# A change to a kernel

A Trainium2 kernel in raw Bass. Each change is traced through the code before it is run; then its result is given, and at the end why.

## The inputs

From the reference program:

~~~python
kernel_name = 'mk_prb_d1_jaxref_r4_9d34b8'
_drawn_inputs = setup_inputs
def setup_inputs(seed: int=0):
    np.random.seed(seed)
    _w = jnp.asarray
    def _L0_attn_setup():
        import jax, jax.numpy as jnp
        import numpy as np
        B, L, C, H, W = (4, 1024, 256, 16, 128)
        D = C // H
        STRIDE = W // 2
        def _local_attention(x, w_qkv, b_qkv, w_out, b_out):
            b, l, c = x.shape
            pad = -l % W
            x = jnp.pad(x, ((0, 0), (0, pad), (0, 0)))
            lp = l + pad
            qkv = (x @ w_qkv + b_qkv).reshape(b, lp, 3, H, D).transpose(2, 0, 3, 1, 4)
            q, k, v = (qkv[0], qkv[1], qkv[2])
            nw = (lp - W) // STRIDE + 1
            idx = jnp.arange(nw)[:, None] * STRIDE + jnp.arange(W)[None, :]
            qw = q[:, :, idx, :]
            kw = k[:, :, idx, :]
            vw = v[:, :, idx, :]
            scores = jnp.einsum('bhnqd,bhnkd->bhnqk', qw, kw) / jnp.sqrt(jnp.float32(D))
            probs = jax.nn.softmax(scores, axis=-1)
            ow = jnp.einsum('bhnqk,bhnkd->bhnqd', probs, vw)
            o = ow.transpose(0, 2, 3, 1, 4).reshape(b, nw * W, c)
            o = o @ w_out + b_out
            return o[:, :l, :]
        key = jax.random.key(seed)
        k0, k1, k2 = jax.random.split(key, 3)
        s = 0.02
        return {'x': jax.random.normal(k0, (B, L, C), jnp.float32), 'w_qkv': jax.random.normal(k1, (C, 3 * C), jnp.float32) * s, 'b_qkv': jnp.zeros((3 * C,), jnp.float32), 'w_out': jax.random.normal(k2, (C, C), jnp.float32) * s, 'b_out': jnp.zeros((C,), jnp.float32)}
    _L0_attn_in = _L0_attn_setup()
    def _L0_ffn_setup():
        import jax, jax.numpy as jnp
        import numpy as np
        TOP_K = 2
        key = jax.random.key(seed)
        k1, k2, k3, k4 = jax.random.split(key, 4)
        B, T, D, H, E = (2, 512, 256, 512, 8)
        x = jax.random.normal(k1, (B, T, D), dtype=jnp.float32)
        w12 = jax.random.normal(k2, (E, 2 * H, D), dtype=jnp.float32) * D ** (-0.5)
        w3 = jax.random.normal(k3, (E, D, H), dtype=jnp.float32) * H ** (-0.5)
        gate_w = jax.random.normal(k4, (E, D), dtype=jnp.float32) * D ** (-0.5)
        return {'x': x, 'w12': w12, 'w3': w3, 'gate_w': gate_w}
    _L0_ffn_in = _L0_ffn_setup()
    _d = {'L0_attn_x': _L0_attn_in['x'], 'L0_attn_w_qkv': _L0_attn_in['w_qkv'], 'L0_attn_b_qkv': _L0_attn_in['b_qkv'], 'L0_attn_w_out': _L0_attn_in['w_out'], 'L0_attn_b_out': _L0_attn_in['b_out'], 'L0_ffn_w12': _L0_ffn_in['w12'], 'L0_ffn_w3': _L0_ffn_in['w3'], 'L0_ffn_gate_w': _L0_ffn_in['gate_w']}
    _x0 = _d['L0_attn_x']
    _d['L0_attn_x'] = jax.random.normal(jax.random.fold_in(jax.random.key(seed), 1), (8, 512, 256), dtype=_x0.dtype)
    del _x0
    return _d
def setup_inputs(seed=0):
    import zlib
    import numpy as np
    out = dict(_drawn_inputs(seed))
    spreads = {'L0_attn_b_qkv': (0.0, 0.285), 'L0_attn_b_out': (0.0, 0.1)}
    factors = {'L0_attn_w_qkv': 7.014}
    for name, (base, spread) in spreads.items():
        noise = np.random.default_rng([zlib.crc32(name.encode()), seed]).standard_normal(out[name].shape)
        drawn = base * np.exp(spread * noise) if base else spread * noise
        out[name] = jnp.asarray(drawn.astype(out[name].dtype))
    for name, factor in factors.items():
        out[name] = (out[name] * factor).astype(out[name].dtype)
    return out
~~~

## The kernel

This version passes the check below. Parts that the changes do not touch are left out, as marked.

~~~python
from contextlib import ExitStack
import concourse.bass as bass
from concourse import mybir
F32 = mybir.dt.float32
BF16 = mybir.dt.bfloat16
F32R = mybir.dt.float32r
I32 = mybir.dt.int32
U32 = mybir.dt.uint32
ALU = mybir.AluOpType
ACT = mybir.ActivationFunctionType
AX_X = mybir.AxisListType.X
AX_XY = mybir.AxisListType.XY
P = 128
B, L, D = 8, 512, 256
NC_D = D // P
TB = L // P
NT = B * TB
H, HD = 16, 16
WIN, STRIDE = 128, 64
NWIN = L // WIN
SPAN = STRIDE * (NWIN - 1) + WIN
HH = H // 2
UNITS = 2 * NWIN
HQ = HH // 2
SCALE = float(HD) ** -0.5
E, FH = 8, 512
FC = FH // P
# ... lines 28 to 34 left out
EARLY = 4
FIRST_EXPERTS = 1
LATE = 6
LAST = B - 1
EXACT_UP = 4
DOWN_ORDER = (3, 0, 1, 2, 6, 7, 5, 4)
DOWN_AT = (0, 1, 4, 6, 8)
BY_DVE_ALONE = 2
EXTRA = 4
OWN = EXTRA + 1
LATER_AT = ((0, 1, 1, 2), (1, 1, 1, 2), (1, 1, 1, 2), (2, 2, 2, 0))
SCATTERS = (4,) + (5,) * 13 + (2,)
WU, WD = NC_D * 2 * FH, FC * D
WE = WU + WD
EPS = 1e-5
BANK = 512
FAR = -3.0e38
ROUND = 1.5 * 2.0 ** 23
GROUPS = ((0, 3), (3, 2), (5, 1))
NLEV = 6
STK = NLEV * HD
DEEP = STK + 2 * HH
BLOCKS = (0, 2, 1, 3)
CHUNKS = 4
NPART = 3
# ... lines 60 to 65 stand in the diff
    def add(self, k=1):
        self.n += k
        return self.n
    def now(self, less=0):
        return self.n - less
def wait_some(eng, sem, value):
    if not (isinstance(value, int) and value == 0):
        eng.wait_ge(sem, value)
def layer(nc, x, wqkv, bqk, bv, wout, bout, gate, wexp, out):
    with ExitStack() as ctx:
        def sb(name, shape, dt=F32):
            return ctx.enter_context(nc.sbuf_tensor(name, shape, dt))
        def shared(name, shape, dt):
            with nc.sbuf_tensor(name, shape, dt) as buffer:
                return buffer
        def sem(name):
            return ctx.enter_context(nc.semaphore(name))
        xs_dram = nc.dram_tensor("xs_scratch", (SLOT_TILES * P, ROW), F32, kind="Internal").ap()
        ys_dram = nc.dram_tensor("ys_scratch", (DUMP_ROW + PADS, D), F32, kind="Internal").ap()
        pd_dram = nc.dram_tensor("parts_scratch", (B, 2, 2, NLEV, P, SPAN), BF16, kind="Internal").ap()
        xt_dram = nc.dram_tensor("xt_scratch", (B, P, NC_D, SPAN), F32, kind="Internal").ap()
        rows_dram = nc.dram_tensor("rows_scratch", (EXTRA * L, D), F32, kind="Internal").ap()
# ... lines 88 to 96 left out
        stack = H * SPAN // 2
        DOWN_HIGH = shared_behind(stack, "DOWN_HIGH", [P, E, FC * D], F32R)
        QALL = sb("QS", [P, 2, H, SPAN], BF16)
        QS = QALL[0:STK]
        BETWEEN = sb("BETWEEN", [P, E * FC * D - 2 * stack])
        at = 3 * FC * D - stack
        XOUT = BETWEEN[:, at:at + 2 * TB * D].rearrange("p (b n d) -> p b n d", b=2, n=TB)
        DENS = BETWEEN[:, at + 2 * TB * D:at + (2 * TB + 1) * D]
        KS = sb("KS", [DEEP, 2, H, SPAN], BF16)[:, ::-1]
        HOT = sb("HOT", [DEEP, HH], BF16)[STK:DEEP]
        EJ = sb("EJ", [1, XS_TILES], I32)[:]
        XTS = shared("XTS", [P, 2, 2, NC_D, P], F32R)
        HTS = shared_behind(4 * D, "HTS", [P, 2, FC, P], F32R)
        WORK = sb("WORK", [P, 4928])
        VW = sb("VW", [P, NWIN, HH, 3 * HD])
        WQKV = sb("WQKV", [P, NC_D, 3 * D])
# ... lines 113 to 119 left out
        SMALL = sb("SMALL", [P, 4 + HH])
        BQK, MNEG = SMALL[:, 0:4], SMALL[:, 4:4 + HH]
        MH = sb("MH", [P, 2, 2 * HH], BF16)
# ... lines 123 to 125 left out
        nq = 4 * SPAN // 2
        PARTS = WORK[:, 0:NPART * nq].bitcast(BF16).rearrange("p (l k t) -> p l k t", l=NPART, k=4)
        at = NPART * nq
        REST = WORK[:, at:at + SPAN]
        at += SPAN
        XNT = WORK[:, at:at + NC_D * SPAN].rearrange("p (c t) -> p c t", c=NC_D)
        at += NC_D * SPAN
        PT = WORK[:, at:at + 4 * BANK].rearrange("p (r n) -> p r n", r=4)
        assert at + 4 * BANK <= 4928
        at = 0
        def work(n):
            nonlocal at
            at += n
            assert at <= 4928
            return WORK[:, at - n:at]
# ... lines 141 to 143 left out
        assert at <= NPART * nq + SPAN
        at = NPART * nq + 3 * SPAN + 2 * BANK
        HID = work(2 * FH).rearrange("p (b n) -> p b n", b=2)
        YS = (SIDE[:], OTS[:].rearrange("p c n -> p (c n)"))
        at = 0
        def temp(n, dt=F32):
            nonlocal at
            at += n
            assert at <= E * WE
            v = WALL[:, at - n:at]
            return v if dt == F32 else v.bitcast(dt)
        at = EARLY * WE
# ... lines 156 to 169 left out
        assert at <= LATE * WE
        at = LATE * WE
        OH1, OH2, RANK, SLOT, PICK = (temp(NT * E).rearrange("p (t e) -> p t e", e=E) for _ in range(5))
        TOT, INC, EXC, RMASK = (temp(NT * E) for _ in range(4))
# ... lines 174 to 190 left out
        spare = QALL[:, 1].rearrange("p h t -> p (h t)")[:, 0:2 * n].bitcast(F32)
# ... lines 192 to 195 left out
        def values_of(n):
            return VW[:, n].rearrange("p h (k d) -> p k h d", k=3)[:, 0:3:2]
        def values_in(bk):
            return bk.rearrange("p (k h d) -> p k h d", k=2, d=HD)
# ... lines 200 to 202 left out
        PS = ctx.enter_context(nc.psum_tensor("PS", [P, 8 * BANK], F32))
        def bank(k, n=1):
# ... lines 205 to 208 left out
        O_BANK, T_BANK, W_BANK, R_BANK = bank(4), bank(5), bank(6), bank(7)
        SHIFT_ROW = T_BANK[STK:DEEP, 0:P // 2].bitcast(BF16)
        TOK_BANK = (bank(5), bank(6))
        FIRST_BANK = (bank(2), bank(3), bank(0), bank(1))
        FIRST_VALUES = (bank(4), bank(7))
# ... lines 214 to 218 left out
        consts_in = sem("consts_in")
        consts_made = sem("consts_made")
        var_ready = sem("var_ready")
        std_ready = sem("std_ready")
        xn_ready = sem("xn_ready")
        tok_full, tok_free = sem("tok_full"), sem("tok_free")
        first_full = sem("first_full")
        values_taken = sem("values_taken")
        temps_done = sem("temps_done")
        xt_out = [None] + [sem(f"xt_out{b}") for b in range(1, B)]
        gates_full, gates_taken = sem("gates_full"), sem("gates_taken")
        xnt_in = sem("xnt_in")
        bv_ready = sem("bv_ready")
        hot_made = sem("hot_made")
        mask_ready = sem("mask_ready")
        ranks_full, ranks_taken = sem("ranks_full"), sem("ranks_taken")
        gap_ready = sem("gap_ready")
        e2_ready = sem("e2_ready")
        bases_ready = sem("bases_ready")
        early_done = sem("early_done")
        pads_ready, pads_out = sem("pads_ready"), sem("pads_out")
# ... lines 240 to 246 stand in the diff
        o_full, o_free = sem("o_full"), sem("o_free")
        sides_ready, recip_ready, turned_ready = sem("sides_ready"), sem("recip_ready"), sem("turned_ready")
        own_scaled, later_scaled = sem("own_scaled"), sem("later_scaled")
        own_ready, later_ready = sem("own_ready"), sem("later_ready")
        r_full, r_free = sem("r_full"), sem("r_free")
        part0_ready = sem("part0_ready")
        parts_ready = sem("parts_ready")
        parts_out = [sem(f"parts_out{blk}") for blk in range(4)]
        stack_in = [[sem(f"stack_in{par}_{half}") for half in range(2)] for par in range(2)]
        scored = sem("scored")
        weights_in = sem("weights_in")
        phase_done = sem("phase_done")
        y_stored = sem("y_stored")
        xs_in = [sem("xs_in0"), sem("xs_in1")]
        xt_full, xt_high, xt_free = sem("xt_full"), sem("xt_high"), sem("xt_free")
        rows_out = [sem(f"rows_out{b}") for b in range(EXTRA)]
        high_ready = [sem("high_ready0"), sem("high_ready1")]
        low_ready = [sem("low_ready0"), sem("low_ready1")]
        h1_full, silu_ready = sem("h1_full"), sem("silu_ready")
        h2_full, hid_done = sem("h2_full"), sem("hid_done")
        ht_full, ht_high, ht_free = sem("ht_full"), sem("ht_high"), sem("ht_free")
# ... lines 268 to 277 left out
        def counts():
            return {k: Count() for k in ("T", "W", "S", "ST", "O", "R", "PV", "NB", "QK")}
# ... lines 280 to 282 left out
        def weights_of(eng, j, half):
            at = eng.value_load(EJ[0:1, bass.ds(j, 1)], min_val=0, max_val=E - 1) * WE
            return WALL[:, bass.ds(at, 2 * NC_D * FH)].rearrange("p (c h n) -> p c h n", c=NC_D, h=2)[:, :, half, :]
# ... lines 286 to 294 left out
        def _(sp):
            xv = x.rearrange("(t p) d -> p t d", p=P)
            for g in range(4):
                sp.dma_start(XN[:, 8 * g:8 * g + 8, :], xv[:, 8 * g:8 * g + 8, :]).then_inc(x_in[g], 16)
            def store_xt(src):
                sp.wait_ge(tok_free, 2 * src + 2)
                sp.dma_start(xt_dram[src], XT[src][:, :, 0:SPAN]).then_inc(xt_out[src], 16)
            def outs(nb, half):
                for n in (2 * half, 2 * half + 1):
                    blk = BLOCKS[n]
                    sp.wait_ge(parts_ready, nb * 4 + n + 1)
                    to = pd_dram[nb, blk // 2, blk % 2].rearrange("l p t -> p l t")
                    if blk < 2:
                        for l, (row, rows) in enumerate(GROUPS):
                            sp.dma_start(to[:, row:row + rows, :],
                                         PARTS[:, l:l + 1, blk, :].to_broadcast([P, rows, SPAN])
                                         ).then_inc(parts_out[blk], 16)
                    else:
                        sp.dma_start(to[:, 0:NPART, :], PARTS[:, :, blk, :]).then_inc(parts_out[blk], 16)
            def backs(nb, par, half):
                for blk in BLOCKS[2 * half:2 * half + 2]:
                    of = pd_dram[nb, blk // 2, half].rearrange("l (d h) t -> (l d) (h t)", h=HH)
                    sp.wait_ge(parts_out[blk], PARTS_OUT[blk // 2] * (nb + 1))
                    stack = (QS, KS)[blk // 2][0:STK, par, half * HH:(half + 1) * HH]
                    if blk < 2:
                        sp.dma_start(stack, of).then_inc(stack_in[par][half], 16)
                    else:
                        for row, rows in GROUPS:
                            sp.dma_start(stack[HD * row:HD * (row + rows)], of[0:HD * rows]
                                         ).then_inc(stack_in[par][half], 16)
            outs(0, 0)
            outs(0, 1)
            backs(0, 0, 0)
            backs(0, 0, 1)
            store_xt(1)
            store_xt(2)
# ... lines 331 to 337 stand in the diff
            for src in range(4, B - 1):
                store_xt(src)
            store_xt(B - 1)
            for src in range(2, B):
                sp.wait_ge(xt_out[src], 16)
            rv = rows_dram.rearrange("(t p) d -> p t d", p=P)
            ov = out.rearrange("(t p) d -> p t d", p=P)
            def load_experts(first, last):
                for e in range(first, last):
                    n = WE // CHUNKS
                    for c in range(CHUNKS):
                        w = slice(e * WE + c * n, e * WE + (c + 1) * n)
                        sp.dma_start(WALL[:, w], wexp[:, w]).then_inc(weights_in if e < LATE else late_in, 16)
            yv = ys_dram[0:DUMP_ROW].rearrange("(k t p) d -> p t k d", k=2, p=P)
            def rest(b):
                t = slice(b * TB, (b + 1) * TB)
                sp.dma_start(XR[:, t, :], xv[:, t, :]).then_inc(rest_in[b], 16)
                for k in range(2):
                    sp.dma_start(YG[:, t, k, :], yv[:, t, k, :]).then_inc(rest_in[b], 16)
            def rows_back(b):
                t = slice(b * TB, (b + 1) * TB)
                sp.wait_ge(rows_out[b], 16)
                sp.dma_start(XN[:, t, :], rv[:, t, :]).then_inc(rows_in[b], 16)
                rest(b)
            def begin(b):
                if b:
                    sp.wait_ge(probs_ready, 2 * UNITS * b + 2)
# ... lines 365 to 367 left out
            def send(b):
                sp.wait_ge(r_free, b * NWIN + (NWIN + 1))
                t = slice(b * TB, (b + 1) * TB)
                sp.dma_start(ov[:, t, :], XN[:, t, :]).then_inc(out_done, 16)
            def keep(b):
                sp.wait_ge(r_free, (b + 1) * NWIN + 1)
                sp.dma_start(rv[:, b * TB:(b + 1) * TB, :], XOUT[:, b % 2]).then_inc(rows_out[b], 16)
            begin(0)
            load_experts(FIRST_EXPERTS, EARLY - 1)
            sp.wait_ge(early_done, 1)
            load_tokens(1)
            load_experts(EARLY - 1, LATE)
            for b in range(1, EXTRA):
# ... lines 381 to 383 left out
                if b == 2:
                    sp.wait_ge(temps_done, 1)
                    sp.wait_ge(pads_out, 16 * PAD_TILES)
                    load_experts(LATE, E)
            keep(EXTRA - 1)
            sp.wait_ge(firsts_out, 16 * NT)
            sp.wait_ge(seconds_out, 16 * NT)
            sp.wait_ge(pads_out, 16 * PAD_TILES)
            xsv = xs_dram.rearrange("(j p) d -> j p d", p=P)
            for j in range(XS_TILES):
                if j > 1:
                    sp.wait_ge(xt_full, j - 1)
                    sp.wait_ge(ids_taken, j - 1)
                sp.dma_start(XS[:, j % 2, :], xsv[min(j, SLOT_TILES - 1)]).then_inc(xs_in[j % 2], 16)
            sp.wait_ge(y_stored, 1)
            rows_back(0)
            sp.dma_start(KS[STK:DEEP, 1], KS[STK:DEEP, 0]).then_inc(hot_back, 16)
            def send_later(src):
                sp.wait_ge(later_ready, (src + 1) * TB)
                t = slice(src * TB, (src + 1) * TB)
                sp.dma_start(ov[:, t, :], XR[:, t, :]).then_inc(out_done, 16)
# ... lines 405 to 420 left out
            for n in range(NWIN):
                sp.wait_ge(r_free, LAST * NWIN + n + 2)
                t = LAST * TB + n
                sp.dma_start(ov[:, t, :], XN[:, t, :]).then_inc(out_done, 16)
            sp.wait_ge(out_done, 16 * (B - 1 + NWIN))
        @block.gpsimd
        def _(pool):
# ... lines 428 to 441 left out
            for part in range(2):
                one(pool.affine_select(out=HOT, in_=HOT, compare_op=ALU.not_equal, fill=1.0, base=-HH * part,
                                       pattern=[[-1, HH]], channel_multiplier=1))
# ... lines 445 to 473 left out
            def combine(t, first, ready):
# ... lines 475 to 477 left out
                pool.tensor_tensor(out=total, in0=total, in1=YG[:, t, 1, :], op=ALU.add).then_inc(ready, 1)
# ... lines 479 to 482 left out
            def later(i):
# ... lines 484 to 488 left out
                else:
                    pool.wait_ge(r_free, src * NWIN + n + 2)
                combine(i, XN[:, i, :], later_ready)
            def find_slots():
# ... lines 493 to 495 left out
                for k, one_hot in enumerate((OH1, OH2)):
# ... lines 497 to 503 left out
            def send(at, rows, done):
                pool.indirect_dma_start(xs_dram, bass.IndirectOffsetOnAxis(SLOTS[:, at:at + 1], 0),
                                        rows, None).then_inc(done, 16)
            def send_rows(n):
                for i in range(sent.now(), sent.add(n)):
                    if i < NT:
                        send(i, XROWS[:, i, :], firsts_out)
                    elif i < NT + PAD_TILES:
# ... lines 512 to 525 left out
            for w, n in enumerate(SCATTERS):
# ... lines 527 to 529 left out
            divide(EXTRA * NWIN - 1)
# ... lines 531 to 547 left out
            for b in range(EXTRA, B):
                for n in range(NWIN):
# ... lines 550 to 553 left out
                    if b * NWIN + n < B * NWIN - 1:
                        divide(b * NWIN + n)
            pool.wait_ge(sides_ready, 2 * B * NWIN)
            pool.wait_ge(r_full, B * NWIN - 1)
            for k in range(NC_D):
                pool.wait_ge(recip_ready, B * NWIN + k)
# ... lines 560 to 562 left out
        def _(act):
            c = counts()
            act.dma_start(WQKV[:], wqkv).then_inc(consts_in, 16)
# ... lines 566 to 572 left out
            act.sem_inc(o_free, 1)
            act.sem_inc(ht_free, 1)
            def take_sqrt(g):
                act.wait_ge(var_ready, g + 1)
                act.activation(STD[:, 8 * g:8 * g + 8], VAR[:, 8 * g:8 * g + 8], ACT.Sqrt).then_inc(std_ready, 1)
            def take_part(blk, bk, full, n):
                wait_some(act, parts_out[blk], PARTS_OUT[blk // 2] * ((c["NB"].add() - 1) // 4))
                act.wait_ge(full, n)
                act.activation(PARTS[:, 0, blk, :], bk[:, 0:SPAN], ACT.Identity,
                               bias=BQK[:, blk:blk + 1]).then_inc(part0_ready, 1)
            def load_expert(e):
                n = WE // CHUNKS
                for c in range(CHUNKS):
                    w = slice(e * WE + c * n, e * WE + (c + 1) * n)
                    act.dma_start(WALL[:, w], wexp[:, w]).then_inc(weights_in, 16)
            def hot_rows(par, half):
                act.activation(KS[STK:DEEP, par, half * HH:(half + 1) * HH, :],
                               HOT.unsqueeze(2).to_broadcast([2 * HH, HH, SPAN]), ACT.Copy).then_inc(hot_made, 1)
            act.wait_ge(consts_made, HOT_MADE)
            hot_rows(0, 0)
            take_sqrt(0)
            hot_rows(0, 1)
# ... lines 595 to 603 stand in the diff
            for i in range(NT // 2):
                if i % 3 == 0 and i // 3 < FIRST_EXPERTS:
                    act.wait_ge(x_in[3], 16)
                    load_expert(i // 3)
                b = 2 * i // TB
                act.wait_ge(tok_full, i + 1)
                act.activation(XT[b][:, :, i % 2 * 2 * P:(i % 2 + 1) * 2 * P],
                               TOK_BANK[i % 2].rearrange("p (c n) -> p c n", c=NC_D), ACT.Copy).then_inc(tok_free, 1)
                if i == 1:
# ... lines 613 to 620 stand in the diff
                if i % 2 == 0 and i >= 4:
                    take_gates(i // 2 - 2)
            take_gates(B - 2)
            take_gates(B - 1)
            def take_shift(par, u):
                n, half = u // 2, u % 2
                to = QALL[STK:DEEP, par, half * HH:(half + 1) * HH, n * STRIDE:n * STRIDE + WIN]
                act.wait_ge(t_full, c["T"].add())
                act.activation(to, SHIFT_ROW.unsqueeze(1).to_broadcast([2 * HH, HH, WIN]), ACT.Copy
                               ).then_inc(t_free, 1)
            def exps(u, q):
                act.wait_ge(st_full, c["ST"].add())
                act.activation(PT[:, 2 * (u % 2) + q, :], ST_BANK[q], ACT.Exp, scale=SCALE).then_inc(probs_ready, 1)
            def sides():
                n = c["O"].add()
                act.wait_ge(o_full, n)
                wait_some(act, turned_ready, n - 1)
                act.activation(SIDE[:], O_SUMS, ACT.Copy).then_inc(sides_ready, 1)
                act.activation(DENS, O_COUNTS, ACT.Copy).then_inc(sides_ready, 1)
                act.wait_ge(sides_ready, 2 * n)
                act.sem_inc(o_free, 1)
            def scale(t, src, ready):
                act.wait_ge(rest_in[src], 48)
                for k in range(2):
                    act.activation(YG[:, t, k, :], YG[:, t, k, :], ACT.Copy, scale=PW[:, k, t:t + 1]).then_inc(ready, 1)
            def batch(b):
                last = b == LAST
                for u in range(UNITS):
                    if not (last and u == UNITS - 1) and not (b == EXTRA and u == 0):
# ... lines 650 to 657 stand in the diff
                    if b >= OWN and u % 2 == 1:
                        scale(b * TB + u // 2, b, own_scaled)
                    if b == 0 and u == 1:
                        act.wait_ge(gap_ready, 2)
                        act.activation(E2, PA, ACT.Exp).then_inc(e2_ready, 1)
                    if u % 2 == 1:
                        if b == EXTRA and u == 1:
# ... lines 665 to 671 stand in the diff
            def bring_table(of):
                act.activation(PROBE, BQK[:, 0:1], of)
            bring_table(ACT.Exp)
            take_shift(0, 0)
            act.wait_ge(xt_out[1], 16)
            act.wait_ge(xt_out[2], 16)
            exps(0, 0)
            exps(0, 1)
            for stage in range(2):
                if stage == 0:
                    for b in range(EXTRA):
                        batch(b)
                    take_shift(EXTRA % 2, 1)
                else:
                    for b in range(EXTRA, B):
                        batch(b)
                    break
                def high_part(j, k, half, used=None):
                    weights = weights_of(act, j, half)
                    if used is not None:
                        act.wait_ge((h1_full, h2_full)[half], used)
                    act.activation(WS[:, 1 - k, half, 0], weights, ACT.Copy
# ... lines 694 to 697 left out
                act.wait_ge(probs_ready, c["ST"].now() + 2)
# ... lines 699 to 701 left out
                def take_ht(j):
                    act.wait_ge(ht_full, j + 1)
                    act.activation(HTS[:, 0], bank(6).rearrange("p (c n) -> p c n", c=FC), ACT.Copy
                                   ).then_inc(ht_high, 1)
                def take_exact_xt(j, k):
                    act.wait_ge(xt_full, j + 1)
                    act.activation(EXACT_XTS[:, k], bank(4 + k)[:, 0:D].rearrange("p (c n) -> p c n", c=NC_D),
                                   ACT.Copy).then_inc(xt_free, 1)
                def take_xt(j, k):
                    act.wait_ge(xt_full, j + 1)
                    act.activation(XTS[:, k, 0], bank(4 + k)[:, 0:D].rearrange("p (c n) -> p c n", c=NC_D),
                                   ACT.Copy).then_inc(xt_high, 1)
                def take_y(j, k, stored):
                    act.wait_ge(y_full, j + 1)
                    wait_some(act, y_out[k], 16 * stored)
                    act.activation(YS[k], bank(7)[:, 0:D], ACT.Copy).then_inc(ys_ready, 1)
                def high_down(n):
# ... lines 719 to 723 left out
                    if e == 5:
                        act.wait_ge(turned_ready, EXTRA * NWIN)
                    act.activation(DOWN_HIGH[:, e], WALL[:, e * WE + WU:(e + 1) * WE], ACT.Copy
# ... lines 727 to 771 left out
        def _(dve):
# ... lines 773 to 785 left out
            for s in (r_free, w_free, ys_ready):
# ... lines 787 to 790 left out
            def variance(g):
                lo, hi = 8 * g, 8 * g + 8
                dve.wait_ge(x_in[g], 16)
                for t in range(lo, hi):
                    dve.bn_stats(out=STAT[:, t, :], in_=XN[:, t, :]).then_inc(dve_step, 1)
                    step.add()
                dve.wait_ge(dve_step, step.now())
                me, mo = STAT[:, lo:hi, 1], STAT[:, lo:hi, 4]
                ve, vo = STAT[:, lo:hi, 2], STAT[:, lo:hi, 5]
                mean, var, dif, tmp = MEAN[:, lo:hi], VAR[:, lo:hi], DIF[:, lo:hi], TMP[:, lo:hi]
# ... lines 801 to 811 left out
            def normalise(g):
                lo, hi = 8 * g, 8 * g + 8
                rs, var, tmp = RS[:, lo:hi], VAR[:, lo:hi], TMP[:, lo:hi]
                dve.wait_ge(std_ready, g + 1)
                link(dve.reciprocal(out=rs, in_=STD[:, lo:hi]))
# ... lines 817 to 820 left out
                for t in range(lo, hi):
# ... lines 822 to 825 left out
            def split(n, first=False):
                blk = BLOCKS[n]
                wait_some(dve, parts_ready, c["QK"].now())
                dve.wait_ge(part0_ready, c["QK"].add())
                dve.wait_ge(*((first_full, n + 1) if first else (w_full, c["W"].add())))
                bk = FIRST_BANK[blk] if first else W_BANK
                rest = dve.scalar_tensor_tensor(out=REST, in0=bk[:, 0:SPAN], scalar=BQK[:, blk:blk + 1],
# ... lines 833 to 835 left out
                else:
                    rest.then_inc(w_free, 1)
                    dve.wait_ge(w_free, c["W"].now() + 1)
# ... lines 839 to 886 left out
            def pads():
                rows = INC.rearrange("p (e t) -> p e t", e=E)[:, :, NT - 1]
                before = EXC.rearrange("p (e t) -> p e t", e=E)[:, :, 0]
                link(tt(SIZE, rows, before, ALU.subtract))
# ... lines 891 to 910 left out
            def take_max():
                k = c["S"].now() % 2
                wait_some(dve, mh_ready, c["S"].now())
                dve.wait_ge(s_full, c["S"].add())
                red(MNEG, S_BANKS.rearrange("p (h k) -> p h k", k=WIN), ALU.max, negate=True).then_inc(s_free, 1)
                dve.wait_ge(s_free, c["S"].now())
                link(dve.tensor_copy(MH[:, k, 0:HH], MNEG))
                tt(MH[:, k, HH:2 * HH], MNEG, MH[:, k, 0:HH], ALU.subtract).then_inc(mh_ready, 1)
# ... lines 919 to 956 left out
            def batch(b, first=None):
                last = b == LAST
                pending = b and not ends(b - 1)
                for u in range(UNITS):
                    if not last and u < 4:
                        split(u)
                    if not (last and u >= UNITS - 3):
                        take_max()
                    if u in (2, 4, 6) or (u == 0 and pending):
                        invert()
                    if first == 0:
                        if u == 0:
                            route(1)
                        if u == 2:
                            take_ranks()
                            bases()
                            pads()
                        if u == 3:
                            experts_of_tiles()
                            shares()
                    if u == 1 and pending:
                        project(b - 1, NWIN - 1)
                    if last and u == UNITS - 1:
                        invert_last()
# ... lines 981 to 987 stand in the diff
                        for n in range(*DOWN_AT[0:2]):
                            low_down(n)
                    project(b, NWIN - 1)
            for stage in range(2):
                if stage == 0:
                    for b in range(EXTRA):
                        batch(b, first=b)
                else:
                    for b in range(EXTRA, B):
                        batch(b)
                    break
                dve.wait_ge(r_free, c["R"].now() + 1)
                def hidden(j, k):
                    dve.wait_ge(silu_ready, j + 3)
                    dve.wait_ge(h2_full, j + 1)
                    tt(HID[:, k, :], HID[:, k, :], bank(2 * k + 1), ALU.mult).then_inc(hid_done, 1)
                def low_xt(j, k):
                    dve.wait_ge(xt_high, j + 1 - EXACT_UP)
                    tt(XTS[:, k, 1], bank(4 + k)[:, 0:D].rearrange("p (c n) -> p c n", c=NC_D),
                       XTS[:, k, 0].bitcast(F32), ALU.subtract).then_inc(xt_free, 1)
                def low_ht(j):
# ... lines 1009 to 1026 left out
                    if j + 2 >= EXACT_UP:
                        low_xt(j + 2, k)
                        low_part(dve, j + 2, k, 1)
                with dve.Fori(EXACT_UP // 2, SLOT_TILES // 2) as i:
                    for k in range(2):
                        j = 2 * i + k
                        low_ht(j)
                        low_part(dve, j + 2, k, 0)
                        hidden(j + 1, 1 - k)
                        low_xt(j + 2, k)
                        low_part(dve, j + 2, k, 1)
                low_ht(SLOT_TILES - 1)
                dve.wait_ge(low_ready[1], XS_TILES - EXACT_UP)
                dve.sem_inc(phase_done, 1)
                dve.wait_ge(phase_done, 3)
        @block.tensor
        def _(pe):
            c = counts()
            def mm(o, a, b, start=True, stop=True):
                return pe.matmul(o, a, b, start=start, stop=stop)
            def project_block(o, blk, xt, full):
                for ch in range(NC_D):
# ... lines 1049 to 1056 stand in the diff
            def turn_pair(i):
                pe.wait_ge(xn_ready, 2 * i + 2)
                if i > 1:
                    pe.wait_ge(tok_free, i - 1)
                for ch in range(NC_D):
                    for k in range(2):
                        last = pe.transpose(TOK_BANK[i % 2][:, (2 * ch + k) * P:(2 * ch + k + 1) * P],
                                            XN[:, 2 * i + k, ch * P:(ch + 1) * P], IDF[:])
                last.then_inc(tok_full, 1)
# ... lines 1066 to 1072 stand in the diff
                                  XT[b][:, ch, j * P:(j + 1) * P], ch == 0, ch == NC_D - 1)
                last.then_inc(gates_full, 1)
            def turn_gates(b):
                pe.wait_ge(gates_taken, b + 1)
                to = G_BANK.rearrange("p (b j e) -> p b j e", b=B, j=TB)[:, b]
                mm(to, GTS[:, b % 2, :], IDF[:].rearrange("p (j e) -> p j e", j=TB)[:, :, 0:E]).then_inc(scored, 1)
            for i in range(NT // 2):
                turn_pair(i)
                if i == 1:
                    pe.wait_ge(gate_in, 16)
                    pe.wait_ge(consts_in, 80)
# ... lines 1084 to 1090 stand in the diff
                if i % 2 == 1 and i >= 3:
                    gates(i // 2 - 1)
            turn_gates(B - 2)
            gates(B - 1)
            pe.wait_ge(bv_ready, NC_D)
            for ch in range(NC_D):
                last = mm(BV_BANK, BVB[:, ch, :], WOUT[:, ch, :], ch == 0, ch == NC_D - 1)
            turn_gates(B - 1)
            def queries_keys(blk):
                pe.wait_ge(w_free, c["W"].now() + 1)
# ... lines 1101 to 1108 stand in the diff
                mm(bank(7)[:, 0:NT * E], BEFORE, MASK.rearrange("p t e -> p (t e)"))
                mm(bank(7)[:, NT * E:2 * NT * E], ONES, MASK.rearrange("p t e -> p (t e)")).then_inc(ranks_full, 1)
            def scores(par, u):
                n, half = u // 2, u % 2
                wait_some(pe, s_free, c["S"].now())
                w = slice(n * STRIDE, n * STRIDE + WIN)
                for h in range(HH):
                    last = mm(S_BANKS[:, h * WIN:(h + 1) * WIN], QS[:, par, half * HH + h, w],
                              KS[0:STK, par, half * HH + h, w])
                last.then_inc(s_full, 1)
                c["S"].add()
            def shift_row():
                g = c["T"].now()
                pe.wait_ge(mh_ready, g + 1)
                wait_some(pe, t_free, g)
                pe.transpose(SHIFT_ROW, MH[:, g % 2, :], IDB).then_inc(t_full, 1)
                c["T"].add()
            def shifted(par, u):
                n, half = u // 2, u % 2
                w = slice(n * STRIDE, n * STRIDE + WIN)
                pe.wait_ge(t_free, c["ST"].now() // 2 + 1)
                for q in range(2):
                    pe.wait_ge(probs_ready, c["ST"].now() + 1)
# ... lines 1132 to 1138 stand in the diff
                n, half = u // 2, u % 2
                if half == 0:
                    pe.wait_ge(o_free, c["O"].now() + 1)
                pe.wait_ge(probs_ready, 2 * c["PV"].now() + 4)
                c["PV"].add()
                cols = slice(half * HD, half * HD + 2 * HD)
                for kind in range(2):
                    for h in range(HH):
                        group, chunk = h % HQ, h // HQ
                        at = kind * D + chunk * P
                        last = mm(O_BANK[group * GROUP:(group + 1) * GROUP, at:at + P],
                                  UNIT[:, cols] if kind else VW[:, n, h, cols],
                                  PT[:, 2 * (u % 2) + chunk, group * WIN:(group + 1) * WIN],
                                  half == 0 and kind == 0 and chunk == 0, half == 1 and kind == 1 and chunk == 1)
                if half:
                    last.then_inc(o_full, 1)
                    c["O"].add()
            def project():
                pe.wait_ge(turned_ready, c["R"].now() + 1)
                pe.wait_ge(r_free, c["R"].now() + 1)
                for ch in range(NC_D):
                    if c["R"].now() == B * NWIN - 1 and ch:
                        pe.wait_ge(turned_ready, B * NWIN + ch)
                    last = mm(R_BANK[:, 0:D], OTS[:, ch, :], WOUT[:, ch, :], ch == 0, ch == NC_D - 1)
                last.then_inc(r_full, 1)
                c["R"].add()
            for half in range(2):
                pe.wait_ge(stack_in[0][half], STACK_IN)
            pe.wait_ge(consts_made, CONSTS)
            pe.wait_ge(hot_made, 4)
            scores(0, 0)
            scores(0, 1)
            shift_row()
            scores(0, 2)
            shift_row()
            shifted(0, 0)
            def batch(b, first=None):
                par, last, ends = b % 2, b == LAST, b in (EXTRA - 1, LAST)
                for u in range(UNITS):
                    if not last:
                        if u == 0:
# ... lines 1180 to 1186 stand in the diff
                    elif not last:
                        k = u + 3 - UNITS
                        if k < 2:
                            pe.wait_ge(stack_in[1 - par][k], STACK_IN * ((b + 1) // 2 + 1))
                        scores(1 - par, k)
                    weighted(u)
                    if u < UNITS - 1:
                        shifted(par, u + 1)
                    elif not last:
                        if b == EXTRA:
                            pe.wait_ge(hot_back, 16)
                        shifted(1 - par, 0)
                    if not (last and u >= UNITS - 2):
                        shift_row()
                    if first == 0 and u == 1:
                        ranks()
                    if first == 0 and u == 3:
                        pe.wait_ge(ranks_taken, 1)
                    if u % 2 == 1 and (u > 1 or (b and b != EXTRA)):
                        project()
                if ends:
                    project()
            for stage in range(2):
# ... lines 1210 to 1216 left out
                pe.wait_ge(r_full, c["R"].now())
                pe.wait_ge(o_free, c["O"].now() + 1)
                pe.wait_ge(t_free, c["T"].now())
                pe.wait_ge(w_free, c["W"].now() + 1)
                pe.wait_ge(s_free, c["S"].now())
                pe.wait_ge(probs_ready, c["ST"].now() + 2)
# ... lines 1223 to 1225 left out
                def tokens(j, k):
                    pe.wait_ge(xs_in[k], (j - k) * 8 + 16)
                    pe.wait_ge(xt_free, j + 1)
                    for ch in range(NC_D):
                        last = pe.transpose(bank(4 + k)[:, ch * P:(ch + 1) * P], XS[:, k, ch * P:(ch + 1) * P], IDF[:])
                    last.then_inc(xt_full, 1)
                def up(j, k, half):
                    full, free = ((h1_full, silu_ready), (h2_full, hid_done))[half]
# ... lines 1234 to 1238 left out
                    for ch in range(NC_D):
                        for lx, lw in ((0, 0), (0, 1), (1, 0)):
                            last = mm(bank(2 * k + half), XTS[:, k, lx, ch, :],
                                      WS[:, 1 - k, half, lw, ch, :], n == 0, n == 3 * NC_D - 1)
                            n += 1
                    last.then_inc(full, 1)
# ... lines 1245 to 1250 left out
                def exact_up(j, k, half, e):
                    full, free = ((h1_full, silu_ready), (h2_full, hid_done))[half]
# ... lines 1253 to 1255 left out
                    for ch in range(NC_D):
                        last = mm(bank(2 * k + half), EXACT_XTS[:, k, ch],
                                  WALL[:, bass.ds(e * WE + (2 * ch + half) * FH, FH)], ch == 0, ch == NC_D - 1)
                    last.then_inc(full, 1)
                high_parts = DOWN_HIGH[:].rearrange("p e n -> p (e n)")
                def down(j, e):
# ... lines 1262 to 1264 left out
                    for f in range(FC):
                        high = high_parts[:, bass.ds(e * WD + f * D, D)]
                        for part, of in ((0, high), (1, high), (0, DOWN_LOW[:, bass.ds(e * WE + f * D, D)])):
                            last = mm(bank(7)[:, 0:D], HTS[:, part, f, :], of, n == 0, n == 3 * FC - 1)
# ... lines 1269 to 1277 left out
                pe.wait_ge(r_free, c["R"].now() + 1)
# ... lines 1279 to 1312 left out
def kernel(**inputs):
# ... lines 1314 to 1319 left out
    def by_lane(w):
        return np.swapaxes(w.reshape(*w.shape[:-1], 4, HH, HD), -1, -2).reshape(w.shape)
# ... lines 1322 to 1342 left out
~~~

## The check

Each version is built for the chip and then run in the instruction-level simulator with its race detector on. The run must end, and the outputs must be finite and agree with the reference within bounds. A version can fail by a data race, a semaphore race, a deadlock, NaN or inf, wrong values, a read of memory that it has not written, or a refusal by the build. The simulator fills memory that was never written with NaN and refuses most reads of bytes that still belong to an earlier tile.

## Change 1, to the kernel above

~~~diff
--- before.py
+++ after.py
@@ -60,6 +60,9 @@
 STACK_IN = (1 + len(GROUPS)) * 16
 PARTS_OUT = (len(GROUPS) * 16, 16)
 GROUP = 32
+VBLOCKS = -(-SPAN // P)
+BLOCK_USES = 4 + VBLOCKS
+VTAKES = (((0, 0, P), (1, STRIDE, P)), ((2, 0, P), (1, 0, STRIDE)), ((3, STRIDE, P),), ((3, 0, STRIDE),))
 class Count:
     def __init__(self, start=0):
         self.n = start
@@ -240,7 +243,7 @@
         firsts_out, seconds_out = sem("firsts_out"), sem("seconds_out")
         ids_made, ids_taken = sem("ids_made"), sem("ids_taken")
         t_full, t_free = sem("t_full"), sem("t_free")
-        w_full, w_free = sem("w_full"), sem("w_free")
+        w_full, w_free, block_taken = sem("w_full"), sem("w_free"), sem("block_taken")
         s_full, s_free = sem("s_full"), sem("s_free")
         mh_ready = sem("mh_ready")
         st_full, probs_ready = sem("st_full"), sem("probs_ready")
@@ -331,7 +334,7 @@
             store_xt(3)
             def load_tokens(b, first=False):
                 if not first:
-                    sp.wait_ge(w_full, b * 8)
+                    sp.wait_ge(w_full, b * BLOCK_USES)
                 sp.dma_start(XNT, xt_dram[b + 1]).then_inc(xnt_in, 16)
             sp.wait_ge(xt_out[1], 16)
             load_tokens(0, True)
@@ -595,9 +598,11 @@
             take_sqrt(1)
             hot_rows(1, 0)
             hot_rows(1, 1)
-            def take_values(n, bk, full, ready):
+            def take_values(i, bk, full, ready):
                 act.wait_ge(full[0], full[1])
-                act.activation(values_of(n), values_in(bk), ACT.Copy).then_inc(ready, 1)
+                for n, lo, hi in VTAKES[i]:
+                    last = act.activation(values_of(n)[lo:hi], values_in(bk)[lo:hi], ACT.Copy)
+                last.then_inc(ready, 1)
             def take_gates(b):
                 act.wait_ge(gates_full, b + 1)
                 act.activation(GTS[:, b % 2, :], GT_BANK[:, b % 2, :], ACT.Copy).then_inc(gates_taken, 1)
@@ -613,8 +618,8 @@
                     act.wait_ge(consts_in, 80)
                     for n, blk in enumerate(BLOCKS):
                         take_part(blk, FIRST_BANK[blk], first_full, n + 1)
-                    for n in range(NWIN):
-                        take_values(n, FIRST_VALUES[n // 2][:, n % 2 * D:(n % 2 + 1) * D], (first_full, 6 + n // 2 * 2),
+                    for take, n in enumerate((0, 1, 1, 2)):
+                        take_values(take, FIRST_VALUES[n // 2][:, n % 2 * D:(n % 2 + 1) * D], (first_full, 6 + n // 2),
                                     values_taken)
                 if i in (3, 10):
                     take_sqrt(2 + i // 10)
@@ -650,8 +655,10 @@
                         take_shift((b + (u + 1) // UNITS) % 2, (u + 1) % UNITS)
                     if not last and u < 4:
                         take_part(BLOCKS[u], W_BANK, w_full, c["W"].add())
-                    elif not last and u < UNITS - 1:
-                        take_values(u - 4, W_BANK[:, 0:D], (w_full, c["W"].add()), w_free)
+                    elif not last and u == 4:
+                        take_values(0, W_BANK[:, 0:D], (w_full, c["W"].add()), w_free)
+                    elif not last and u == UNITS - 2:
+                        take_values(1, W_BANK[:, 0:D], (w_full, c["W"].add()), block_taken)
                     if b >= EXTRA and u % 2 == 0:
                         for i in range(*later_tiles(b, u // 2)):
                             scale(i, i // TB, later_scaled)
@@ -665,7 +672,8 @@
                             act.wait_ge(y_stored, 1)
                         sides()
                     if u == UNITS - 1 and not last:
-                        take_values(NWIN - 1, W_BANK[:, 0:D], (w_full, c["W"].add()), w_free)
+                        take_values(2, W_BANK[:, 0:D], (w_full, c["W"].now()), w_free)
+                        take_values(3, T_BANK[:, 0:D], (w_full, c["W"].add()), w_free)
                     if not (last and u == UNITS - 1):
                         exps((u + 1) % UNITS, 0)
                         exps((u + 1) % UNITS, 1)
@@ -981,7 +989,7 @@
                     if u % 2 == 1 and u > 1:
                         project(b, u // 2 - 1)
                 if not last:
-                    c["W"].add(NWIN)
+                    c["W"].add(VBLOCKS)
                 if ends(b):
                     if not last:
                         invert()
@@ -1049,8 +1057,9 @@
                     last = mm(o, WQKV[:, ch, blk * P:(blk + 1) * P], xt[:, ch, 0:SPAN], ch == 0, ch == NC_D - 1)
                 last.then_inc(full, 1)
             def project_values(o, n, xt, full):
+                rows = min(P, SPAN - n * P)
                 for ch in range(NC_D):
-                    last = mm(o, xt[:, ch, n * STRIDE:n * STRIDE + WIN], WQKV[:, ch, 2 * D:3 * D],
+                    last = mm(o[0:rows], xt[:, ch, n * P:n * P + rows], WQKV[:, ch, 2 * D:3 * D],
                               ch == 0, ch == NC_D - 1)
                 last.then_inc(full, 1)
             pe.wait_ge(consts_made, IDENTITY_MADE)
@@ -1066,7 +1075,7 @@
             def gates(b):
                 pe.wait_ge(tok_free, 2 * b + 2)
                 if b == 0:
-                    pe.wait_ge(values_taken, NWIN)
+                    pe.wait_ge(values_taken, len(VTAKES))
                 for ch in range(NC_D):
                     for j in range(TB):
                         last = mm(GT_BANK[j * GROUP:(j + 1) * GROUP, b % 2, :], GW[:, ch, :],
@@ -1084,7 +1093,7 @@
                     pe.wait_ge(tok_free, 2)
                     for blk in BLOCKS:
                         project_block(FIRST_BANK[blk][:, 0:SPAN], blk, XT[0], first_full)
-                    for n in range(NWIN):
+                    for n in range(VBLOCKS):
                         project_values(FIRST_VALUES[n // 2][:, n % 2 * D:(n % 2 + 1) * D], n, XT[0], first_full)
                 if i % 2 == 1 and i >= 5:
                     turn_gates(i // 2 - 2)
@@ -1101,8 +1110,9 @@
                 project_block(W_BANK[:, 0:SPAN], blk, XNT, w_full)
                 c["W"].add()
             def values(n):
-                pe.wait_ge(w_free, c["W"].now() + 1)
-                project_values(W_BANK[:, 0:D], n, XNT, w_full)
+                last = n == VBLOCKS - 1
+                pe.wait_ge(w_free, c["W"].now() + (0 if last else 1))
+                project_values(T_BANK[:, 0:D] if last else W_BANK[:, 0:D], n, XNT, w_full)
                 c["W"].add()
             def ranks():
                 pe.wait_ge(mask_ready, 2)
@@ -1132,7 +1142,14 @@
                     for hq in range(HQ):
                         h = q * HQ + hq
                         o = ST_BANK[q][:, hq * WIN:(hq + 1) * WIN]
-                        last = mm(o, KS[:, par, half * HH + h, w], QALL[0:DEEP, par, half * HH + h, w])
+                        moving = QALL[0:DEEP, par, half * HH + h, w]
+                        if n % 2 == 0:
+                            last = mm(o, KS[:, par, half * HH + h, w], moving)
+                        else:
+                            for part in range(2):
+                                at = (n + 1 - part) * STRIDE
+                                last = mm(o[part * STRIDE:(part + 1) * STRIDE],
+                                          KS[:, par, half * HH + h, at:at + STRIDE], moving)
                     last.then_inc(st_full, 1)
                     c["ST"].add()
             def weighted(u):
@@ -1180,7 +1197,7 @@
                             pe.wait_ge(xnt_in, b * 16 + 16)
                         if u < 4:
                             queries_keys(BLOCKS[u])
-                        else:
+                        elif u < BLOCK_USES:
                             values(u - 4)
                     if u < UNITS - 3:
                         scores(par, u + 3)
~~~

### Trace

1. The hunks in order:
   - Constants: VBLOCKS, BLOCK_USES and VTAKES.
   - New semaphore `block_taken`.
   - SP `load_tokens` waits `b * BLOCK_USES`.
   - ACT `take_values(i, ...)` copies partition ranges into VW.
   - ACT preamble takes use banks 4 and 7 and `first_full`.
   - ACT batch takes at u = 4, 6 and 7, from W_BANK (bank 6) and T_BANK (bank 5).
   - DVE adds VBLOCKS to W.
   - PE `project_values` works on 128-row blocks.
   - PE `gates` waits `len(VTAKES)`.
   - PE preamble projects VBLOCKS blocks.
   - PE `values(n)` sends the last block to T_BANK.
   - PE `shifted` splits odd windows in two matmuls.
   - PE calls `values` only for u < BLOCK_USES.

2. Constants. NWIN = 512 // 128 = 4, SPAN = 64*3 + 128 = 320, VBLOCKS = 3, BLOCK_USES = 7, UNITS = 8, HH = 8, STK = 96 and DEEP = 96 + 16 = 112. Block rows are 128, 128 and min(128, 320 - 256) = 64. The slice 256:320 lies inside XNT, whose last dim is SPAN, and inside XT[0].

3. Does VW hold the right tokens? VTAKES in token terms:
   - Take 0 (block 0, tokens 0-127) fills window 0 and lanes 64-127 of window 1 with tokens 64-127.
   - Take 1 (block 1, tokens 128-255) fills window 2 (128-255) and lanes 0-63 of window 1 with 128-191.
   - Take 2 (block 1) puts 192-255 in lanes 64-127 of window 3.
   - Take 3 (block 2) puts 256-319 in lanes 0-63 of window 3.

   Odd windows hold their halves swapped. All 128 lanes of all four windows are written.

4. Does PT have the same key order? In `shifted`, `at = (n + 1 - part) * STRIDE`. For n = 1, part 0 gives 128 into o[0:64] and part 1 gives 64 into o[64:128]. For n = 3 they are 256 and 192. Both match VW lane for lane. `take_max` and the sum against UNIT do not depend on key order, and HOT rows of KS are the same for every token. The query side `moving` is unswapped, as is `take_shift`. The sums are the same up to rounding.

5. Are the split matmuls legal? The stationary operand is 112 rows by 64 columns. Outputs start at partitions 0 and 64, which are allowed column positions. Each is a single start-and-stop matmul. Its start clears bits, not data, in its own quadrants of the bank, and nothing accumulates there, so earlier heads' columns survive. The `st_full` increment sits on the last matmul, and the Trainium skill (TensorE: Matmul & The Clock Gate) states that matmuls complete in program order.

6. Preamble. `first_full` reaches 4 with the q/k blocks, then 5, 6 and 7. Takes run for n = 0, 1, 1, 2 with waits 6, 6, 6, 7. Blocks 0 and 1 share bank 4, and waiting for 6 keeps ACT out until both are written. Block 2 is in bank 7 at wait 7, and only lanes 0-63 are read, exactly those written. `values_taken` reaches 4 = len(VTAKES), which `gates(0)` waits for.

7. The W ledger per batch. PE increments `w_full` 7 times (four blocks, then values 0, 1, 2 at u = 4, 5, 6). `w_free` gets four from DVE splits, one each from takes 0, 2 and 3: 7, on top of the initial one. DVE counts 4 + VBLOCKS = 7. ACT adds four, then at u = 4 (7b+5), at u = 6 (7b+6), and at u = 7 uses now() for take 2 and add() (7b+7) for take 3. PE, DVE, ACT and SP (`b * 7`) all agree. After seven batches W = 49, and the exit wait of 50 is reachable.

8. Can W_BANK be overwritten early? values(1) waits 7b+6, which needs take 0. values(2) waits 7b+6 again, already met, but it writes T_BANK. The next W_BANK write, batch b+1 u = 0, waits 7(b+1)+1, which needs takes 2 and 3. Take 1 increments `block_taken`, which nobody waits on; it precedes take 2 on ACT's strict FIFO, so take 2's increment covers it. The first copy inside a two-copy take, with no increment, is covered the same way. Could a wrong increment meet a wait? Take 2 needs only w_full 7b+6 and may run before values(2) ends, raising `w_free` to 7b+7, but no pending wait other than one already satisfied lies there.

9. T_BANK is shared with SHIFT_ROW. `SHIFT_ROW = T_BANK[STK:DEEP, ...]` is partitions 96-111, quadrant 3. values(2) writes o[0:64], quadrants 0 and 1. ACT may read SHIFT_ROW while PE writes block 2, or read block 2 while PE transposes into SHIFT_ROW. The Trainium skill (PSUM — Partial Sum Buffer) states that different quadrants of one bank run clean and that a start clears bits only in the quadrants written. All these matmuls span the full row direction, so no two row tiles collide. Where one batch directly follows another, the previous reader of quadrants 0-1 is take 3 of the batch before, closed by the u = 0 wait on `w_free`. At the expert phase `tokens` reuses bank 5 after `pe.wait_ge(w_free, c["W"].now() + 1)`.

10. Does a take overwrite VW that `weighted` still reads?
   - Take 0 waits for values(0), issued at PE u = 4 after weighted(3); windows 0 and 1 are finished.
   - Take 1 waits for values(1), issued at u = 5 before weighted(5), and it writes window 2, which weighted(5) reads. The w_full wait alone would not suffice. But ACT runs `sides()` at u = 5, with `act.wait_ge(o_full, n)`, and weighted(5) carries that increment. Take 1 comes at u = 6, after it. Closed.
   - Takes 2 and 3 come after `sides()` of u = 7, so weighted(7) is done with window 3.

   The next reads, in batch b+1, come after PE's u = 0 wait on `w_free`.

11. Cycle? ACT u = 6 needs values(1) of PE u = 5, which needs take 0 of ACT u = 4, which needs values(0) of PE u = 4. ACT's u = 4 `take_shift` takes T number 6, which PE issued at u = 3. ACT u = 7 needs values(2), PE u = 6, whose wait is already met. PE u = 7 needs nothing from takes 1 to 3. No cycle. XNT is reloaded after w_full 7b, hence after block 2 has read it.

12. Operand forms. ACT copies start at partitions 0 or 64, with equal input and output lanes and fp32 PSUM reads. `values_of(n)[lo:hi]` and `values_in(bk)[lo:hi]` are both [64 or 128, 2, 8, 16]. The local names `at`, `last` and `rows` shadow nothing used later in their functions. One more semaphore is a small addition. Left-out lines, such as the definitions of G_BANK and GT_BANK or any other wait on `first_full`, cannot be examined.

13. Weighing. No printed line yields a fault. The riskiest new access is block 2 in T_BANK beside SHIFT_ROW, closed by the partition ranges 0-63 against `T_BANK[STK:DEEP, ...]`. Next is take 1 over window 2, closed by `act.wait_ge(o_full, n)` at u = 5. The remaining risk is a stale count in unseen lines or a detector stricter than bank and quadrant. The forecast is a pass.

Verdict before the run: it passes the check (chance of passing: 84 in 100).

### Result

The version passed the check.

## Why change 1 passed

A near version failed with a data race:

~~~text
PsumBankConflict: PSUM bank conflict (core 0): Activation READ(PS) and the earlier PE WRITE(PS) both use PSUM bank 6, partitions 0-31, and nothing orders them: the earlier instruction is PE instruction #428 and engine Activation is only synchronized with PE instructions through #424.
Prior Instruction I-4953 :  PE Matmult out=[dt.float32@PS_set+3328:[[4096, 64], [1, 256]]] in=[dt.float32@WQKV_set+1280:[[1536, 128], [1, 256]], dt.float32@WORK_set+2816:[[4928, 128], [1, 64]]] start_tensor_calc=False stop_tensor_calc=True tile_size=(128, 64) tile_position=(0, 0)  update:S[w_full]++1
[cut]
~~~

From that version to this one:

~~~diff
--- before.py
+++ after.py
@@ -674,5 +674,5 @@
                     if u == UNITS - 1 and not last:
                         take_values(2, W_BANK[:, 0:D], (w_full, c["W"].now()), w_free)
-                        take_values(3, W_BANK[:, D:2 * D], (w_full, c["W"].add()), w_free)
+                        take_values(3, T_BANK[:, 0:D], (w_full, c["W"].add()), w_free)
                     if not (last and u == UNITS - 1):
                         exps((u + 1) % UNITS, 0)
@@ -1113,5 +1113,5 @@
                 last = n == VBLOCKS - 1
                 pe.wait_ge(w_free, c["W"].now() + (0 if last else 1))
-                project_values(W_BANK[:, D:2 * D] if last else W_BANK[:, 0:D], n, XNT, w_full)
+                project_values(T_BANK[:, 0:D] if last else W_BANK[:, 0:D], n, XNT, w_full)
                 c["W"].add()
             def ranks():
~~~

The easiest place to break is `pe.wait_ge(w_free, c["W"].now() + (0 if last else 1))`. For the last block it asks `w_free` for 7b+6, which `values(1)` already required. So `values(2)` may start while `take_values(1, W_BANK[:, 0:D], ...)` still reads block 1, since that take increments only `block_taken`.

What keeps it right is `T_BANK[:, 0:D] if last`: block 2 goes to bank 5, and the pending read stays in bank 6. In bank 5, block 2 uses partitions 0-63 and `SHIFT_ROW` 96-111, which are different quadrants.

The near version put block 2 in `W_BANK[:, D:2 * D]`. The message shows the write at `PS_set+3328`, which is 6*512 + 256, with 64 rows and `update:S[w_full]++1`: that is `values(2)`. The reader's own line is not shown, but the counts fit take 1. At u = 6 `take_shift` has waited for the transpose of PE's u = 5; a `project()` of two matmuls and the two of `values(2)` follow it, which matches #424 and #428. Take 2, at u = 7, comes after `sides()`, hence after weighted(7).

The deciding rule, that two engines may not share a bank and quadrant unordered even at disjoint columns, is a skill page's (PSUM); the message enforces it.

On a chip. No chip run of this version is shown, and a pass in the simulator leaves that open.

The trace in hindsight. The forecast was right. Step 8 decided it: the last block's wait is already met, "but it writes T_BANK"; step 9 closed the sharing of bank 5.

Step 8 is false where it says take 2 "may run before values(2) ends". ACT's u = 7 `sides()` precedes take 2 and waits for `o_full` from weighted(7), which PE issues after `values(2)`. Step 10 itself places take 2 after that `sides()`. The access to bank 6 really open during `values(2)` is take 1, which step 8 names only for its increment.

Step 8's "nobody waits on" `block_taken`, and step 12, cover printed lines only. The pass settles, for the simulator, step 13's doubts about stale unseen counts and a stricter detector.

Three smaller claims do not hold either. Step 7's "exit wait of 50" is not printed: the printed `pe.wait_ge(w_free, c["W"].now() + 1)` stands before the expert phase, which by ACT's and DVE's stage loops follows the first EXTRA = 4 batches, so there W is 28 and the wait asks for 29. Step 10's last sentence fails for the last batch, where PE calls no `queries_keys`; there `weighted` waits on `probs_ready`, and ACT issues those `exps` after takes 2 and 3. Step 11's "PE u = 7 needs nothing from takes 1 to 3" is false for take 1: weighted(7) waits for the `exps` of unit 7, which ACT issues at u = 6 after take 1. No cycle follows, since take 1 needs only PE work up to u = 5.

To carry over. When a change relaxes a wait before a matmul because it writes another place, check that this place is another PSUM bank or quadrant, not just other columns, than what another engine may still be reading.
